# A change to a kernel

A Trainium2 kernel in Tile for eight cores. Each change is traced through the code before it is run; then its result is given, and at the end why.

## The inputs

From the reference program:

~~~python
kernel_name = 'mk_seq_postln_d1_jaxref_r2_72dee5'
_drawn_inputs = setup_float32
def setup_float32(seed: int=0):
    np.random.seed(seed)
    _w = jnp.asarray
    def _L0_attn_setup():
        import jax, jax.numpy as jnp
        import numpy as np
        D_MODEL = 512
        NUM_HEADS = 16
        B, S = (1, 2048)
        key = jax.random.key(0)
        kx, kq, kk, kv, ko = jax.random.split(key, 5)
        std = (1.0 / D_MODEL) ** 0.5
        def trunc(k):
            return std * jax.random.truncated_normal(k, -3.0, 3.0, (D_MODEL, D_MODEL), dtype=jnp.float32)
        return {'x': jax.random.normal(kx, (B, S, D_MODEL), dtype=jnp.float32), 'W_Q': trunc(kq), 'W_K': trunc(kk), 'W_V': trunc(kv), 'W_O': trunc(ko)}
    _L0_attn_in = _L0_attn_setup()
    def _L0_ffn_setup():
        import jax, jax.numpy as jnp
        import numpy as np
        B, S, D, E = (2, 1024, 512, 8)
        key = jax.random.key(0)
        ks = jax.random.split(key, 5)
        x = jax.random.normal(ks[0], (B, S, D), dtype=jnp.float32)
        router_w = jax.random.normal(ks[1], (E, D), dtype=jnp.float32) * 0.02
        router_b = jnp.zeros((E,), dtype=jnp.float32)
        expert_w = jax.random.normal(ks[2], (E, D, D), dtype=jnp.float32) * 0.02
        expert_b = jnp.zeros((E, D), dtype=jnp.float32)
        return {'x': x, 'router_w': router_w, 'router_b': router_b, 'expert_w': expert_w, 'expert_b': expert_b}
    _L0_ffn_in = _L0_ffn_setup()
    _d = {'L0_attn_x': _L0_attn_in['x'], 'L0_attn_W_Q': _L0_attn_in['W_Q'], 'L0_attn_W_K': _L0_attn_in['W_K'], 'L0_attn_W_V': _L0_attn_in['W_V'], 'L0_attn_W_O': _L0_attn_in['W_O'], 'L0_ffn_router_w': _L0_ffn_in['router_w'], 'L0_ffn_router_b': _L0_ffn_in['router_b'], 'L0_ffn_expert_w': _L0_ffn_in['expert_w'], 'L0_ffn_expert_b': _L0_ffn_in['expert_b']}
    _x0 = _d['L0_attn_x']
    _d['L0_attn_x'] = jax.random.normal(jax.random.fold_in(jax.random.key(0), 1), (8, 1024, 512), dtype=_x0.dtype)
    del _x0
    return _d
def setup_float32(seed=0):
    import zlib
    import numpy as np
    out = dict(_drawn_inputs(seed))
    spreads = {'L0_ffn_router_b': (0.0, 0.1), 'L0_ffn_expert_b': (0.0, 0.347)}
    factors = {}
    for name, (base, spread) in spreads.items():
        noise = np.random.default_rng([zlib.crc32(name.encode()), seed]).standard_normal(out[name].shape)
        drawn = base * np.exp(spread * noise) if base else spread * noise
        out[name] = jnp.asarray(drawn.astype(out[name].dtype))
    for name, factor in factors.items():
        out[name] = (out[name] * factor).astype(out[name].dtype)
    return out
def setup_inputs():
    return {k: jnp.asarray(v).astype(jnp.bfloat16) for k, v in setup_float32(0).items()}
~~~

## The kernel

This version passes the check below.

~~~python
from collections import deque
from contextlib import ExitStack
from concourse import mybir
import concourse.bass as bass
from concourse.libnrt import ArmIdentity
from concourse.replica_groups import get_dma_mask_from_physical
ALL = ("core_a", "core_b", "hbm")
def input_shard_spec():
    return {
        "L0_ffn_expert_w": (ALL, None, None),
    }
GROUPS = [(0, 1, 2, 3), (4, 5)]
GOF = {t: g for g, ts in enumerate(GROUPS) for t in ts}
NGS = [len(ts) + 7 for ts in GROUPS]
NG = max(NGS)
PER = [1.3, 1.3, 1.3, 1.7, 1.8]
FLAG = 6
LO, HI = 1e-15, 1e15
BLOCKS = [(0, 256), (256, 256), (512, 256), (768, 128), (896, 128)]
BY_LOGICAL = {a.logical: a for a in (ArmIdentity(k, n=128) for k in range(128))}
def mask_to_0(arm, r):
    base = arm.logical - arm.logical % 8
    return get_dma_mask_from_physical(int(BY_LOGICAL[base + r]), int(BY_LOGICAL[base]))
def kernel(tc, ins, outs):
    nc = tc.nc
    bf = mybir.dt.bfloat16
    f32 = mybir.dt.float32
    ACT = mybir.ActivationFunctionType
    ALU = mybir.AluOpType
    AX = mybir.AxisListType
    out = outs[0]
    x = ins["L0_attn_x"]
    W = [ins["L0_attn_W_" + c] for c in "QKVO"]
    rw, rb = ins["L0_ffn_router_w"], ins["L0_ffn_router_b"]
    ew, eb = ins["L0_ffn_expert_w"], ins["L0_ffn_expert_b"]
    NT = 8
    groups = [list(range(8))]
    with ExitStack() as st:
        cst = st.enter_context(tc.sbuf_pool(name="cst", bufs=1))
        wk = st.enter_context(tc.sbuf_pool(name="wk", bufs=2))
        pp = st.enter_context(tc.sbuf_pool(name="pp", bufs=3))
        ps_s = st.enter_context(tc.psum_pool(name="ps_s", bufs=5))
        ps_m = st.enter_context(tc.psum_pool(name="ps_m", bufs=3))
        dr = st.enter_context(tc.tile_pool(name="dr", bufs=1, space=bass.MemoryType.DRAM))
        ident = cst.tile([128, 128], bf, name="ident")
        ones = cst.tile([128, 128], bf, name="ones")
        desc = cst.tile([128, 8], f32, name="desc")
        mhalf = cst.tile([128, 1], f32, name="mhalf")
        i32 = mybir.dt.int32
        trii = cst.tile([128, 128], bf, name="trii")
        tri = cst.tile([128, 128], bf, name="tri")
        thr = cst.tile([128, 8, 4], f32, name="thr")
        low = cst.tile([128, 8, 8], f32, name="low")
        tix = cst.tile([128, NG, 8], f32, name="tix")
        ohall = cst.tile([128, NT, 8], bf, name="ohall")
        wall = cst.tile([128, NT], f32, name="wall")
        ohpad = cst.tile([128, 2, 128], bf, name="ohpad")
        ebp = cst.tile([128, 512], bf, name="ebp")
        rbb = cst.tile([128, 8], bf, name="rbb")
        xn = cst.tile([128, NT, 512], bf, name="xn")
        wn = cst.tile([128, 4, 4, 512], bf, name="wn")
        en = cst.tile([128, 4, 512], bf, name="en")
        xv = x.rearrange("b (t p) d -> p b t d", p=128)
        def wv(i):
            return W[i].rearrange("(t p) d -> p t d", p=128)
        nc.scalar.dma_start(out=wn[:, 0], in_=wv(0))
        nc.scalar.dma_start(out=wn[:, 2], in_=wv(2))
        for arm in tc.SwitchCoreId([mybir.EngineType.SP], n=128):
            mine = xv[:, arm.logical % 8]
            nc.sync.dma_start(out=xn[:, 0:2], in_=mine[:, 0:2])
            nc.sync.dma_start(out=wn[:, 1], in_=wv(1))
            nc.sync.dma_start(out=xn[:, 2:NT], in_=mine[:, 2:NT])
        nc.sync.dma_start(out=wn[:, 3], in_=wv(3))
        nc.sync.dma_start(out=en[:], in_=ew[0].rearrange("(t p) d -> p t d", p=128))
        rwn = cst.tile([8, 512], bf, name="rwn")
        nc.sync.dma_start(out=rwn[:], in_=rw[:, :])
        nc.vector.memset(ebp[:], 0.0)
        nc.sync.dma_start(out=ebp[0:8, :], in_=eb[:, :])
        nc.sync.dma_start(out=rbb[:], in_=rb[:].unsqueeze(0).to_broadcast([128, 8]))
        zer = cst.tile([128, 512], bf, name="zer")
        nc.vector.memset(zer[:], 0.0)
        nc.vector.memset(ones[:], 1.0)
        nc.vector.memset(mhalf[:], -0.5)
        nc.gpsimd.affine_select(out=ident[:], in_=ones[:], pattern=[[-1, 128]], compare_op=ALU.is_equal, fill=0.0, base=0, channel_multiplier=1)
        nc.vector.memset(ohpad[:], 0.0)
        nc.gpsimd.affine_select(out=tri[:], in_=ones[:], pattern=[[1, 128]], compare_op=ALU.is_gt, fill=0.0, base=0, channel_multiplier=-1)
        nc.gpsimd.affine_select(out=trii[:], in_=ones[:], pattern=[[1, 128]], compare_op=ALU.is_ge, fill=0.0, base=0, channel_multiplier=-1)
        nc.vector.memset(low[:], 1.0)
        nc.gpsimd.affine_select(out=low[:], in_=low[:], pattern=[[1, 8], [-1, 8]], compare_op=ALU.is_gt, fill=0.0, base=0, channel_multiplier=0)
        nc.gpsimd.iota(thr[:], pattern=[[0, 8], [128, 4]], base=0, channel_multiplier=0, allow_small_or_imprecise_dtypes=True)
        nc.gpsimd.iota(tix[:], pattern=[[1, NG], [0, 8]], base=0, channel_multiplier=0, allow_small_or_imprecise_dtypes=True)
        nc.gpsimd.iota(desc[:], pattern=[[-1, 8]], base=8, channel_multiplier=0, allow_small_or_imprecise_dtypes=True)
        xT = cst.tile([128, 4, 1024], bf, name="xT")
        wT = cst.tile([128, 4, 4, 512], bf, name="wT")
        eT = cst.tile([128, 4, 512], bf, name="eT")
        eTall = cst.tile([128, 8, 2048], bf, name="eTall")
        rwT = cst.tile([128, 4, 8], bf, name="rwT")
        QK = cst.tile([128, 4, 2, 1024], bf, name="QK")
        V = cst.tile([128, NT, 16, 33], bf, name="V")
        nc.vector.memset(V[:, :, :, 32:33], 1.0)
        rcall = cst.tile([128, NT, 16], f32, name="rcall")
        x1 = cst.tile([128, NT, 512], bf, name="x1")
        gat = [dr.tile([8, 128, 512], bf, name=f"gat{t}")[:].rearrange("r p f -> p r f") for t in range(3)]
        gat += [wn[:, 0:2].rearrange("p a b f -> p (a b) f"), wn[:, 2:4].rearrange("p a b f -> p (a b) f")]
        gat += [cst.tile([128, 8, 514 if t == FLAG else 512], bf, name=f"gat{t}")[:] for t in range(5, 8)]
        nc.vector.memset(gat[FLAG][:, :, 512:514], 0.0)
        xs = [dr.tile([n * 128, 512], bf, name=f"xs{g}") for g, n in enumerate(NGS)]
        ys = [dr.tile([n * 128, 512], bf, name=f"ys{g}") for g, n in enumerate(NGS)]
        xg0 = cst.tile([128, NGS[0], 512], bf, name="xg0")
        yg = xn
        sloti = cst.tile([128, NT], i32, name="sloti")
        tei = [cst.tile([128, n], i32, name=f"tei{g}") for g, n in enumerate(NGS)]
        evac = [0]
        def copy_alt(o, i):
            evac[0] += 1
            if evac[0] % 2:
                nc.vector.tensor_copy(o, i)
            else:
                nc.scalar.copy(o, i)
        def transpose4(dst, srcs, cp):
            p = ps_m.tile([128, 4, 128], bf, name="tp", tag="m")
            for j, s in enumerate(srcs):
                nc.tensor.transpose(p[:, j], s, ident[:])
            cp(dst, p[:])
        def do_xT(t, cp):
            transpose4(xT[:, :, t * 128:(t + 1) * 128], [xn[:, t, c * 128:(c + 1) * 128] for c in range(4)], cp)
        def do_wT(i, c, cp):
            transpose4(wT[:, i, c].rearrange("p (t o) -> p t o", t=4), [wn[:, i, t, c * 128:(c + 1) * 128] for t in range(4)], cp)
        def do_qk(hg, t0, n, cp):
            for i0 in range(0, n, 256):
                pq = ps_m.tile([128, 2, 256], f32, name="pq", tag="m")
                ts = slice(t0 + i0, t0 + i0 + 256)
                for i in range(2):
                    for c in range(4):
                        nc.tensor.matmul(pq[:, i], wT[:, i, c, hg * 128:(hg + 1) * 128], xT[:, c, ts], start=c == 0, stop=c == 3)
                cp(QK[:, hg, :, ts], pq[:])
        def do_v(t, cp):
            pv = ps_m.tile([128, 512], f32, name="pv", tag="m")
            for c in range(4):
                nc.tensor.matmul(pv[:], xT[:, c, t * 128:(t + 1) * 128], wT[:, 2, c], start=c == 0, stop=c == 3)
            cp(V[:, t, :, 0:32], pv[:].rearrange("p (h d) -> p h d", h=16))
        vcp = nc.vector.tensor_copy
        order = ExitStack()
        order.enter_context(tc.manual_schedule(engines={mybir.EngineType.PE, mybir.EngineType.SP, mybir.EngineType.Pool}))
        for t in range(2):
            do_xT(t, copy_alt)
        for i in range(2):
            for c in range(4):
                do_wT(i, c, copy_alt)
        for hg in range(4):
            do_qk(hg, 0, 256, vcp)
        for c in range(4):
            do_wT(2, c, copy_alt)
        for t in range(2):
            do_v(t, vcp)
        with tc.collective(replica_groups=groups, shared_outs=[eTall[:]] + gat, sems=NT + 1) as cc:
            def expert_bcast():
                inc = cc.remote_dma_broadcast_einops(eTall[:], eT[:].rearrange("p c o -> p (c o)"), remote_sem=cc.sems[NT], repeat="R p f -> S p R f")
                cc.wait_inc(cc.sems[NT], inc, acquire=[eTall[:]])
            def do_eT(c):
                transpose4(eT[:, c].rearrange("p (t o) -> p t o", t=4), [en[:, t, c * 128:(c + 1) * 128] for t in range(4)], vcp)
            def do_rwT():
                p = ps_m.tile([128, 4, 8], bf, name="tpr", tag="m")
                for c in range(4):
                    nc.tensor.transpose(p[:, c], rwn[:, c * 128:(c + 1) * 128], ident[0:8, 0:8])
                vcp(rwT[:], p[:])
            def layernorm(dst, h, on_act=False):
                st6 = wk.tile([128, 6], f32, name="st6")
                mv = wk.tile([128, 2], f32, name="mv")
                rs = wk.tile([128, 1], f32, name="rs")
                nc.vector.bn_stats(st6[:], h)
                nc.vector.bn_aggr(mv[:], st6[:])
                nc.vector.tensor_scalar_add(rs[:], mv[:, 1:2], 1e-5)
                nc.gpsimd.tensor_tensor(rs[:], rs[:], mhalf[:], op=ALU.pow)
                if on_act:
                    nb = wk.tile([128, 1], f32, name="nb")
                    nc.vector.scalar_tensor_tensor(nb[:], mv[:, 0:1], -1.0, rs[:], op0=ALU.mult, op1=ALU.mult)
                    nc.scalar.activation(dst, h, ACT.Identity, bias=nb[:], scale=rs[:])
                else:
                    nc.vector.tensor_scalar(dst, h, mv[:, 0:1], rs[:], op0=ALU.subtract, op1=ALU.mult)
            yns = {}
            state = {"tail": False}
            def post_yT(t):
                yT = wk.tile([128, 4, 128], bf, name="yT")
                transpose4(yT[:], [yns[t][:, c * 128:(c + 1) * 128] for c in range(4)], vcp)
                state[t] = dict(yT=yT)
            def post_o(t):
                yT = state[t]["yT"]
                po = ps_m.tile([128, 512], f32, name="po", tag="m")
                for c in range(4):
                    nc.tensor.matmul(po[:], yT[:, c], wT[:, 3, c], start=c == 0, stop=c == 3)
                h = wk.tile([128, 512], f32, name="h")
                nc.vector.tensor_add(h[:], po[:], xn[:, t])
                layernorm(x1[:, t], h[:])
            def post_x1T(t):
                x1T = wk.tile([128, 4, 128], bf, name="x1T", bufs=3)
                transpose4(x1T[:], [x1[:, t, c * 128:(c + 1) * 128] for c in range(4)], vcp)
                state[t]["x1T"] = x1T
            def post_router(t):
                x1T = state[t]["x1T"]
                pl = ps_m.tile([128, 8], f32, name="pl", tag="m")
                for c in range(4):
                    nc.tensor.matmul(pl[:], x1T[:, c], rwT[:, c], start=c == 0, stop=c == 3)
                lg = wk.tile([128, 8], f32, name="lg")
                lmax = wk.tile([128, 1], f32, name="lmax")
                nlm = wk.tile([128, 1], f32, name="nlm")
                ex = wk.tile([128, 8], f32, name="ex")
                sm = wk.tile([128, 1], f32, name="sm")
                oh = wk.tile([128, 8], f32, name="oh", bufs=3)
                m2 = wk.tile([128, 1], f32, name="m2")
                nc.vector.tensor_add(lg[:], pl[:], rbb[:])
                nc.vector.reduce_max(lmax[:], lg[:], axis=AX.X)
                nc.vector.tensor_scalar_mul(nlm[:], lmax[:], -1.0)
                nc.scalar.activation(ex[:], lg[:], ACT.Exp, bias=nlm[:], accum_out=sm[:])
                nc.vector.scalar_tensor_tensor(oh[:], lg[:], lmax[:], desc[:], op0=ALU.is_ge, op1=ALU.mult)
                nc.vector.reduce_max(m2[:], oh[:], axis=AX.X)
                if t in GOF:
                    nc.vector.tensor_scalar(ohall[:, t], oh[:], m2[:], None, op0=ALU.is_equal)
                else:
                    nc.vector.tensor_scalar(oh[:], oh[:], m2[:], None, op0=ALU.is_equal)
                nc.vector.reciprocal(wall[:, t:t + 1], sm[:])
                state[t].update(oh=oh)
            def post_ohT(t):
                op = ohpad[:, t % 2]
                nc.vector.tensor_copy(op[:, 0:8], ohall[:, t] if t in GOF else state[t]["oh"][:])
                pt = ps_m.tile([128, 128], bf, name="pt", tag="m")
                nc.tensor.transpose(pt[:], op, ident[:])
                ohT = wk.tile([128, 128], bf, name="ohT", bufs=8)
                vcp(ohT[:], pt[:])
                state[t]["ohT"] = ohT
            def post_bias(t, dense=False):
                ohT = state[t]["ohT"]
                pb = ps_s.tile([128, 512], f32, name="s") if state["tail"] else ps_m.tile([128, 512], f32, name="pb", tag="m")
                nc.tensor.matmul(pb[:], ohT[:], ebp[:], start=True, stop=dense or t not in GOF)
                if t in GOF and not dense:
                    nc.tensor.matmul(pb[:], ident[:], yg[:, t], start=False, stop=True)
                    state[t]["acc"] = pb
                else:
                    acc = wk.tile([128, 512], f32, name="acc", bufs=1)
                    vcp(acc[:], pb[:])
                    state[t]["acc"] = acc
            def post_expert(t, e):
                x1T, acc, oh = state[t]["x1T"], state[t]["acc"], state[t]["oh"]
                pe = ps_s.tile([128, 512], f32, name="s") if t == 7 else ps_m.tile([128, 512], f32, name="pe", tag="m")
                for c in range(4):
                    nc.tensor.matmul(pe[:], x1T[:, c], eTall[:, e, c * 512:(c + 1) * 512], start=c == 0, stop=c == 3)
                nc.vector.scalar_tensor_tensor(acc[:], pe[:], oh[:, e:e + 1], acc[:], op0=ALU.mult, op1=ALU.add)
            def unsafe_rows(ot):
                ok = wk.tile([128, 128], bf, name="ok", bufs=1)
                cn = wk.tile([128, 1], f32, name="cn", bufs=1)
                rc = rcall[:].rearrange("p t h -> p (t h)")
                nc.vector.tensor_scalar(ok[:], rc, LO, None, op0=ALU.is_ge)
                nc.vector.scalar_tensor_tensor(ok[:], rc, HI, ok[:], op0=ALU.is_le, op1=ALU.mult)
                nc.vector.tensor_reduce(cn[:], ok[:], axis=AX.X, op=ALU.add)
                nc.vector.tensor_scalar(ot[:, 512:514], cn[:].to_broadcast([128, 2]), -1.0, 128.0, op0=ALU.mult, op1=ALU.add)
            def any_unsafe():
                fs = wk.tile([128, 1], f32, name="fs", bufs=1)
                fb = wk.tile([128, 1], bf, name="fb", bufs=1)
                fi = wk.tile([128, 1], i32, name="fi", bufs=1)
                nc.vector.tensor_reduce(fs[:], gat[FLAG][:, 1:8, 512], axis=AX.X, op=ALU.add)
                nc.vector.tensor_add(fb[:], fs[:], state["ot", FLAG][:, 512:513])
                pf = ps_m.tile([128, 1], f32, name="pf", tag="m")
                nc.tensor.matmul(pf[:], ones[:], fb[:], start=True, stop=True)
                vcp(fi[:], pf[:])
                return nc.values_load(fi[0:1, 0:1], min_val=0, max_val=1 << 20, skip_runtime_bounds_check_because="a sum of at most 131072 counts")
            def safe_attention(t):
                yns[t] = wk.tile([128, 512], bf, name="yn", bufs=4)
                PT = xT[:, 0:1].rearrange("p a (k q) -> p (a k) q", q=128)
                n = (t + 1) * 128
                sc = float(32 ** -0.5)
                for h in range(16):
                    r, hg = h % 4 * 32, h // 4
                    mx = wk.tile([128, 2], f32, name="mx", bufs=1)
                    nb = wk.tile([128, 1], f32, name="nbs", bufs=1)
                    rc = wk.tile([128, 1], f32, name="rc", bufs=1)
                    P = pp.tile([128, 4, 512], bf, name="P")
                    hs = []
                    for i, c0 in enumerate(range(0, n, 512)):
                        w = min(512, n - c0)
                        s = ps_s.tile([128, 512], f32, name="s")
                        nc.tensor.matmul(s[:, 0:w], QK[r:r + 32, hg, 0, t * 128:t * 128 + 128], QK[r:r + 32, hg, 1, c0:c0 + w], start=True, stop=True, tile_position=(r, 0))
                        hh = wk.tile([128, 512], f32, name="h")
                        vcp(hh[:, 0:w], s[:, 0:w])
                        if c0 + w == n:
                            v = hh[:, w - 128:w]
                            nc.gpsimd.affine_select(out=v, in_=v, pattern=[[-1, 128]], compare_op=ALU.is_ge, fill=-3.0e38, base=0, channel_multiplier=1)
                        nc.vector.reduce_max(mx[:, i:i + 1], hh[:, 0:w], axis=AX.X)
                        hs.append((i, w, hh))
                    if len(hs) == 2:
                        nc.vector.tensor_tensor(mx[:, 0:1], mx[:, 0:1], mx[:, 1:2], op=ALU.max)
                    nc.vector.tensor_scalar_mul(nb[:], mx[:, 0:1], -sc)
                    for i, w, hh in hs:
                        nc.scalar.activation(P[:, i, 0:w], hh[:, 0:w], ACT.Exp, bias=nb[:], scale=sc)
                    for k0 in range(0, t + 1, 4):
                        m = min(4, t + 1 - k0)
                        p = ps_m.tile([128, 4, 128], bf, name="tp", tag="m")
                        for k in range(m):
                            nc.tensor.transpose(p[:, k], P[:, k0 // 4, k * 128:k * 128 + 128], ident[:])
                        vcp(PT[:, k0:k0 + m], p[:, 0:m])
                    y = ps_m.tile([128, 33], f32, name="y", tag="m")
                    for k in range(t + 1):
                        nc.tensor.matmul(y[:], PT[:, k], V[:, k, h], start=k == 0, stop=k == t)
                    nc.vector.reciprocal(rc[:], y[:, 32:33])
                    nc.vector.tensor_scalar(yns[t][:, h * 32:h * 32 + 32], y[:, 0:32], rc[:], None, op0=ALU.mult)
            def safe_path():
                with tc.For_i(0, 8) as b:
                    nc.sync.dma_start(out=xn[:], in_=xv[:, bass.ds(b, 1)].rearrange("p b t d -> p (b t) d"))
                    for t in range(NT):
                        do_xT(t, vcp)
                    for hg in range(4):
                        do_qk(hg, 0, 1024, vcp)
                    for t in range(NT):
                        do_v(t, vcp)
                    for t in range(NT):
                        safe_attention(t)
                        post_yT(t)
                        post_o(t)
                        post_x1T(t)
                        post_router(t)
                        if t in GOF:
                            vcp(state[t]["oh"][:], ohall[:, t])
                        post_ohT(t)
                        post_bias(t, True)
                        for e in range(8):
                            post_expert(t, e)
                        ot = wk.tile([128, 512], bf, name="ot", bufs=3)
                        h2 = wk.tile([128, 512], f32, name="h")
                        nc.vector.scalar_tensor_tensor(h2[:], state[t]["acc"][:], wall[:, t:t + 1], x1[:, t], op0=ALU.mult, op1=ALU.add)
                        layernorm(ot[:], h2[:])
                        nc.sync.dma_start(out=out[bass.ds(b, 1), t * 128:t * 128 + 128, :].rearrange("b p d -> (b p) d"), in_=ot[:])
            def post_final(t):
                if t == FLAG:
                    ot = cst.tile([128, 514], bf, name="otf")
                    unsafe_rows(ot)
                else:
                    ot = wk.tile([128, 512], bf, name="ot", bufs=3)
                text = ot[:, 0:512]
                h2 = wk.tile([128, 512], f32, name="h")
                nc.vector.scalar_tensor_tensor(h2[:], state[t]["acc"][:], wall[:, t:t + 1], x1[:, t], op0=ALU.mult, op1=ALU.add)
                layernorm(text, h2[:], state["tail"])
                for arm in tc.SwitchCoreId([mybir.EngineType.Pool], n=128):
                    r = arm.logical % 8
                    if r == 0:
                        cc.wait_inc(cc.sems[t], sum(mask_to_0(arm, k).bit_count() for k in range(1, 8)), acquire=[gat[t][:, 1:8]])
                    else:
                        to = BY_LOGICAL[arm.logical - r]
                        cc.remote_dma(gat[t][:, r], ot[:], remote_sem=cc.sems[t], pid=to.pa.pnc, routing_id=arm.pa.rid, dma_engine_mask=mask_to_0(arm, r))
                state["ot", t] = ot
            def post_store(t):
                for arm in tc.SwitchCoreId([mybir.EngineType.SP], n=128):
                    if arm.logical % 8 == 0:
                        nc.sync.dma_start(out=out[0, t * 128:t * 128 + 128, :], in_=state["ot", t][:, 0:512])
                        nc.sync.dma_start(out=out[1:8, t * 128:t * 128 + 128, :].rearrange("r p f -> p r f"), in_=gat[t][:, 1:8, 0:512])
            def dispatch(g):
                ts = GROUPS[g]
                n, ng = len(ts), NGS[g]
                a, b = ts[0], ts[-1] + 1
                cum = ps_m.tile([128, n + 1, 8], f32, name="cum", tag="m")
                for t in range(n + 1):
                    if t < n:
                        nc.tensor.matmul(cum[:, t], tri[:], ohall[:, a + t], start=t == 0, stop=True, skip_group_check=True)
                    for u in range(t):
                        nc.tensor.matmul(cum[:, t], ones[:], ohall[:, a + u], start=False, stop=t == n and u == n - 1, skip_group_check=True)
                cnt = wk.tile([128, 8, 4], f32, name="cnt", bufs=1)
                T = wk.tile([128, 8], f32, name="T", bufs=1)
                S8 = wk.tile([128, 8, 8], f32, name="S8", bufs=1)
                S = wk.tile([128, 8], f32, name="S", bufs=1)
                En = wk.tile([128, 8], f32, name="En", bufs=1)
                S128 = wk.tile([128, 8], f32, name="S128", bufs=1)
                sl = wk.tile([128, 4, 8], f32, name="sl", bufs=1)
                slot = wk.tile([128, 4], f32, name="slot", bufs=1)
                ti = wk.tile([128, NG, 8], f32, name="ti", bufs=1)
                te = wk.tile([128, NG], f32, name="te", bufs=1)
                nc.vector.tensor_tensor(cnt[:], cum[:, n].unsqueeze(2).to_broadcast([128, 8, 4]), thr[:], op=ALU.is_gt)
                nc.vector.tensor_reduce(T[:], cnt[:], axis=AX.X, op=ALU.add)
                nc.vector.tensor_tensor(S8[:], T[:].unsqueeze(1).to_broadcast([128, 8, 8]), low[:], op=ALU.mult)
                nc.vector.tensor_reduce(S[:], S8[:], axis=AX.X, op=ALU.add)
                nc.vector.tensor_scalar_mul(S128[:], S[:], 128.0)
                nc.vector.tensor_tensor(sl[:, 0:n], cum[:, 0:n], S128[:].unsqueeze(1).to_broadcast([128, n, 8]), op=ALU.add)
                nc.vector.tensor_tensor(sl[:, 0:n], sl[:, 0:n], ohall[:, a:b], op=ALU.mult)
                nc.vector.tensor_reduce(slot[:, 0:n], sl[:, 0:n], axis=AX.X, op=ALU.add)
                nc.vector.tensor_scalar_min(sloti[:, a:b], slot[:, 0:n], float(ng * 128 - 1))
                sc = []
                for t in ts:
                    i = nc.gpsimd.indirect_dma_start(out=xs[g][:, :], out_offset=bass.IndirectOffsetOnAxis(ap=sloti[:, t:t + 1], axis=0), in_=x1[:, t], in_offset=None)
                    for k in sc:
                        tc.declare_no_dep(i.ins, k.ins, reason="the scatters write distinct rows")
                    sc.append(i)
                state["sc", g] = sc
                nc.vector.tensor_add(En[:], S[:], T[:])
                nc.vector.tensor_tensor(ti[:, 0:ng], En[:].unsqueeze(1).to_broadcast([128, ng, 8]), tix[:, 0:ng], op=ALU.is_le)
                nc.vector.tensor_reduce(te[:, 0:ng], ti[:, 0:ng], axis=AX.X, op=ALU.add)
                nc.vector.tensor_scalar_min(te[:, 0:ng], te[:, 0:ng], 7.0)
                nc.vector.tensor_copy(tei[g][:], te[:, 0:ng])
            def gload(g):
                ng = NGS[g]
                parts = [(xg0[:, 0:2], 0, 2), (xg0[:, 2:6], 2, 6), (xg0[:, 6:ng], 6, ng)] if g == 0 else [(xT[:].rearrange("p a (b f) -> p (a b) f", f=512), 0, 8), (en[:], 8, ng)]
                for buf, a, b in parts:
                    ld = nc.sync.dma_start(out=buf[:, 0:b - a], in_=xs[g][a * 128:b * 128, :].rearrange("(i p) d -> p i d", p=128))
                    for k in state["sc", g]:
                        tc.add_manual_dep(ld.ins, k.ins.name, mybir.DependencyInfo(mybir.DependencyClass.Sync, mybir.DependencyReason.DATA), reason="reads the scattered rows")
                    for i in range(a, b):
                        state["xg", g, i] = buf[:, i - a]
            def greg(g, i):
                state["reg", g, i] = nc.values_load(
                    tei[g][0:1, i:i + 1], engines=(mybir.EngineType.PE,), min_val=0, max_val=7,
                    skip_runtime_bounds_check_because="a count of expert ends clamped to 7")
            def gx(g, i):
                xgT = wk.tile([128, 4, 128], bf, name="xgT", bufs=2)
                transpose4(xgT[:], [state["xg", g, i][:, c * 128:(c + 1) * 128] for c in range(4)], nc.scalar.copy if state["tail"] else vcp)
                state["g", g, i] = xgT
            def gm(g, i):
                xgT = state["g", g, i]
                r = state["reg", g, i]
                pe = ps_m.tile([128, 512], f32, name="pe", tag="m")
                for c in range(4):
                    nc.tensor.matmul(pe[:], xgT[:, c], eTall[:, bass.ds(r, 1), c * 512:(c + 1) * 512].rearrange("p a f -> p (a f)"), start=c == 0, stop=c == 3)
                ysb = wk.tile([128, 512], bf, name="ysb", bufs=8)
                nc.scalar.copy(ysb[:], pe[:])
                nc.gpsimd.dma_start(out=ys[g][i * 128:(i + 1) * 128, :], in_=ysb[:])
            def combine(g):
                for t in GROUPS[g]:
                    nc.gpsimd.indirect_dma_start(out=yg[:, t], out_offset=None, in_=ys[g][:, :], in_offset=bass.IndirectOffsetOnAxis(ap=sloti[:, t:t + 1], axis=0))
            def zero_xs():
                for g, n in enumerate(NGS):
                    nc.sync.dma_start(out=xs[g][:, :].rearrange("(i p) d -> p i d", p=128), in_=zer[:].unsqueeze(1).to_broadcast([128, n, 512]))
            def item(cost, f, *a):
                return cost, lambda: f(*a)
            done = set()
            def proj(f, *a):
                f(*a)
                done.add((f, *a[:2]))
            def l_proj(q0):
                t = q0 // 128
                return ([item(0.3, proj, do_xT, t, vcp), item(0.3, proj, do_xT, t + 1, vcp), item(1.05, proj, do_qk, 0, q0, 256, vcp),
                         item(1.05, proj, do_v, t, vcp), item(1.05, proj, do_v, t + 1, vcp)]
                        + [item(1.05, proj, do_qk, hg, q0, 256, copy_alt if q0 < 768 else vcp) for hg in range(1, 4)])
            def need(*key):
                while key not in done:
                    c, f = fill.popleft()
                    f()
                    clk[0] += c
            def chain_of(q0, nq, *end):
                ts = range(q0 // 128, (q0 + nq) // 128)
                return ([[item(0.3, post_yT, t) for t in ts], [item(1.05, post_o, t) for t in ts]] + ([[]] if nq > 128 else [])
                        + [[item(0.3, post_x1T, t) for t in ts], [item(0.2, post_router, t) for t in ts], [item(0.07, post_ohT, t) for t in ts] + list(end)])
            def l_group(g):
                r = [item(0.3, gx, g, 0)]
                for i in range(NGS[g]):
                    if i + 1 < NGS[g]:
                        r.append(item(0.3, gx, g, i + 1))
                    if i + 4 < NGS[g]:
                        r.append(item(0.1, greg, g, i + 4))
                    r.append(item(1.05, gm, g, i))
                return r
            def l_out(ts):
                r = []
                for t in ts:
                    r.append(item(0.35, post_bias, t))
                    if t not in GOF:
                        r += [item(1.05, post_expert, t, e) for e in range(8)]
                    r.append(item(0, post_final, t))
                    r.append(item(0, post_store, t))
                return r
            chain = deque()
            fill = deque()
            lazy = []
            clk = [0.0]
            def lazily(delay, items):
                lazy.extend((clk[0] + delay, c, f) for c, f in items)
            def consume(budget, stage=True):
                todo = deque(chain.popleft() if stage and chain else ())
                while todo or budget > 0:
                    late = next((v for v in lazy if v[0] <= clk[0]), None)
                    if todo:
                        c, f = todo.popleft()
                    elif fill:
                        c, f = fill.popleft()
                    elif late:
                        lazy.remove(late)
                        _, c, f = late
                    else:
                        return
                    f()
                    budget -= c
                    clk[0] += c
            def start(g):
                dispatch(g)
                gload(g)
                lazily(6, [item(0.1, greg, g, i) for i in range(4)])
                lazily(12, l_group(g) + [item(0, finish, g)])
            def finish(g):
                combine(g)
                lazy[0:0] = [(clk[0] + 7, c, f) for c, f in l_out(GROUPS[g])]
            def av(q0, nq, hg, yp, kts, Ps, last):
                nkt, nqt = (q0 + nq) // 128, nq // 128
                for kt in kts:
                    if kt > 1:
                        need(do_v, kt, vcp)
                for i, kt in enumerate(kts):
                    o0 = max(0, kt * 128 - q0)
                    for h in range(4):
                        for a in range(o0 // 128, nqt):
                            nc.tensor.matmul(yp[:, a, h], Ps[:, h, i * nq + a * 128 - o0:i * nq + a * 128 - o0 + 128], V[:, kt, hg * 4 + h],
                                             start=kt == 0 and h == 0 and a == 0, stop=kt == nkt - 1 or (a == 0 and nqt == 2 and kt == nkt - 2), skip_group_check=True)
                if last:
                    t0 = q0 // 128
                    rc = rcall[:, t0:t0 + nqt, hg * 4:hg * 4 + 4].unsqueeze(3)
                    nc.vector.reciprocal(rc, yp[:, :, :, 32:33])
                    for a in range(nqt):
                        nc.vector.tensor_tensor(yns[t0 + a][:, hg * 128:(hg + 1) * 128].rearrange("p (h d) -> p h d", h=4), yp[:, a, :, 0:32],
                                                rcall[:, t0 + a, hg * 4:hg * 4 + 4].unsqueeze(2).to_broadcast([128, 4, 32]), op=ALU.mult)
            fill.extend(l_proj(256) + [item(0, zero_xs)] + [item(0.3, do_wT, 3, c, vcp) for c in range(4)] + [item(0.3, do_rwT)])
            fill.extend(l_proj(512) + [item(0.3, do_eT, c) for c in range(4)] + [item(0, expert_bcast)] + l_proj(768))
            pend = None
            for bi, (q0, nq) in enumerate(BLOCKS):
                kpu = 512 // nq
                nkt = (q0 + nq) // 128
                nqt = nq // 128
                def after_first(b):
                    end = {1: [item(0.5, start, 0)], 2: [item(0.5, start, 1)]}
                    end.update({b: [item(0, lambda t=t: lazily(0, l_out((t,))))] for b, t in ((3, 6), (4, 7))})
                    stages = chain_of(*BLOCKS[b], *end.get(b, ()))
                    for i, v in enumerate(stages):
                        if i < len(chain):
                            chain[i] = chain[i] + v
                        else:
                            chain.append(v)
                per = PER[bi]
                for a in range(nqt):
                    yns[q0 // 128 + a] = wk.tile([128, 512], bf, name="yn", bufs=4)
                for hg in range(4):
                    yp = None
                    for k0 in range(0, nkt, kpu):
                        kts = list(range(k0, min(nkt, k0 + kpu)))
                        ss = []
                        if q0:
                            need(do_qk, hg, q0 // 256 * 256)
                        for h in range(4):
                            s = ps_s.tile([128, 512], f32, name="s")
                            ss.append(s)
                        n = 0
                        for i, kt in enumerate(kts):
                            o0 = max(0, kt * 128 - q0)
                            n = i * nq + nq - o0
                            for h in range(4):
                                r = h * 32
                                nc.tensor.matmul(ss[h][:, i * nq:n], QK[r:r + 32, hg, 1, kt * 128:(kt + 1) * 128],
                                                 QK[r:r + 32, hg, 0, q0 + o0:q0 + nq], start=True, stop=True, tile_position=(r, 0))
                        Ps = pp.tile([128, 4, 512], bf, name="P")
                        for h in range(4):
                            nc.scalar.activation(Ps[:, h, 0:n], ss[h][:, 0:n], ACT.Exp, scale=float(32 ** -0.5))
                        for i, kt in enumerate(kts):
                            if kt * 128 >= q0:
                                v = Ps[:, :, i * nq:i * nq + 128]
                                if i == 1 and nq == 256:
                                    nc.gpsimd.affine_select(out=v, in_=v, pattern=[[0, 4], [1, 128]], compare_op=ALU.is_ge, fill=0.0, base=0, channel_multiplier=-1)
                                else:
                                    nc.vector.tensor_tensor(v, v, trii[:].unsqueeze(1).to_broadcast([128, 4, 128]), op=ALU.mult)
                        c = clk[0]
                        clk[0] += 1.0
                        consume(per)
                        clk[0] = max(clk[0], c + 2.1)
                        if pend is not None:
                            av(*pend)
                        if bi and hg == 0 and k0 == 0:
                            after_first(bi - 1)
                        if yp is None:
                            yp = ps_m.tile([128, nqt, 4, 33], f32, name="yp", tag="m")
                        pend = (q0, nq, hg, yp, kts, Ps, kts[-1] == nkt - 1)
            av(*pend)
            after_first(4)
            state["tail"] = True
            while chain or lazy:
                c = clk[0]
                consume(2.4)
                clk[0] = max(clk[0], c + 1.0)
            unsafe = any_unsafe()
            order.close()
        with tc.If(unsafe):
            safe_path()
~~~

## The check

Each version is built for the chip and then run in the instruction-level simulator with its race detector on. The run must end, and the outputs must be finite and agree with the reference within bounds. A version can fail by a data race, a semaphore race, a deadlock, NaN or inf, wrong values, a read of memory that it has not written, or a refusal by the build. The simulator fills memory that was never written with NaN and refuses most reads of bytes that still belong to an earlier tile. Tile gives a tile its slot at its first write; tiles of one tag take their slots in the order in which the code first writes them, while other ready work may be reordered; a deadlock over slots is found when the kernel is built. The race detector takes semaphore waits and drains, with what follows from them, as order. Queue order serves between TensorE's matmuls and transposes, except in the row-tile case below; on another engine it does not order a compute instruction's write after an earlier compute instruction's read, whatever the distance. It also counts as data races, when nothing orders them, two engines on one PSUM bank and 32-partition quadrant, reads included; two matmuls from different row tiles of one tiling mode into one bank and quadrant; and two Pool instructions in which different Q7 cores both read or both write the same 16 partitions, the cores being counted from each operand's start partition. A wait on an engine's compute instruction covers its earlier compute instructions. Most reads of SBUF or PSUM bytes last written under another tensor's name are refused, padding included.

## Change 1, to the kernel above

~~~diff
--- before.py
+++ after.py
@@ -14,6 +14,7 @@
 NGS = [len(ts) + 7 for ts in GROUPS]
 NG = max(NGS)
 PER = [1.3, 1.3, 1.3, 1.7, 1.8]
+TAIL = [1.0, 4.2, 1.0, 3.2, 1.0, 2.4]
 FLAG = 6
 LO, HI = 1e-15, 1e15
 BLOCKS = [(0, 256), (256, 256), (512, 256), (768, 128), (896, 128)]
@@ -172,12 +173,14 @@
                 nc.vector.bn_aggr(mv[:], st6[:])
                 nc.vector.tensor_scalar_add(rs[:], mv[:, 1:2], 1e-5)
                 nc.gpsimd.tensor_tensor(rs[:], rs[:], mhalf[:], op=ALU.pow)
+                last = None
                 if on_act:
                     nb = wk.tile([128, 1], f32, name="nb")
-                    nc.vector.scalar_tensor_tensor(nb[:], mv[:, 0:1], -1.0, rs[:], op0=ALU.mult, op1=ALU.mult)
+                    last = nc.vector.scalar_tensor_tensor(nb[:], mv[:, 0:1], -1.0, rs[:], op0=ALU.mult, op1=ALU.mult)
                     nc.scalar.activation(dst, h, ACT.Identity, bias=nb[:], scale=rs[:])
                 else:
                     nc.vector.tensor_scalar(dst, h, mv[:, 0:1], rs[:], op0=ALU.subtract, op1=ALU.mult)
+                return last
             yns = {}
             state = {"tail": False}
             def post_yT(t):
@@ -257,7 +260,8 @@
                 fs = wk.tile([128, 1], f32, name="fs", bufs=1)
                 fb = wk.tile([128, 1], bf, name="fb", bufs=1)
                 fi = wk.tile([128, 1], i32, name="fi", bufs=1)
-                nc.vector.tensor_reduce(fs[:], gat[FLAG][:, 1:8, 512], axis=AX.X, op=ALU.add)
+                first = nc.vector.tensor_reduce(fs[:], gat[FLAG][:, 1:8, 512], axis=AX.X, op=ALU.add)
+                tc.add_manual_dep(first.ins, state["ln", 7].ins.name, mybir.DependencyInfo(mybir.DependencyClass.NoSync, mybir.DependencyReason.SCHED_ONLY), reason="not ahead of the last rows")
                 nc.vector.tensor_add(fb[:], fs[:], state["ot", FLAG][:, 512:513])
                 pf = ps_m.tile([128, 1], f32, name="pf", tag="m")
                 nc.tensor.matmul(pf[:], ones[:], fb[:], start=True, stop=True)
@@ -337,7 +341,12 @@
                 text = ot[:, 0:512]
                 h2 = wk.tile([128, 512], f32, name="h")
                 nc.vector.scalar_tensor_tensor(h2[:], state[t]["acc"][:], wall[:, t:t + 1], x1[:, t], op0=ALU.mult, op1=ALU.add)
-                layernorm(text, h2[:], state["tail"])
+                state["ln", t] = layernorm(text, h2[:], state["tail"])
+                state["ot", t] = ot
+                lazily(1.5, [item(0, post_send, t)])
+                lazily(4.0, [item(0, post_store, t)])
+            def post_send(t):
+                ot = state["ot", t]
                 for arm in tc.SwitchCoreId([mybir.EngineType.Pool], n=128):
                     r = arm.logical % 8
                     if r == 0:
@@ -345,7 +354,6 @@
                     else:
                         to = BY_LOGICAL[arm.logical - r]
                         cc.remote_dma(gat[t][:, r], ot[:], remote_sem=cc.sems[t], pid=to.pa.pnc, routing_id=arm.pa.rid, dma_engine_mask=mask_to_0(arm, r))
-                state["ot", t] = ot
             def post_store(t):
                 for arm in tc.SwitchCoreId([mybir.EngineType.SP], n=128):
                     if arm.logical % 8 == 0:
@@ -417,7 +425,7 @@
                     nc.tensor.matmul(pe[:], xgT[:, c], eTall[:, bass.ds(r, 1), c * 512:(c + 1) * 512].rearrange("p a f -> p (a f)"), start=c == 0, stop=c == 3)
                 ysb = wk.tile([128, 512], bf, name="ysb", bufs=8)
                 nc.scalar.copy(ysb[:], pe[:])
-                nc.gpsimd.dma_start(out=ys[g][i * 128:(i + 1) * 128, :], in_=ysb[:])
+                nc.sync.dma_start(out=ys[g][i * 128:(i + 1) * 128, :], in_=ysb[:])
             def combine(g):
                 for t in GROUPS[g]:
                     nc.gpsimd.indirect_dma_start(out=yg[:, t], out_offset=None, in_=ys[g][:, :], in_offset=bass.IndirectOffsetOnAxis(ap=sloti[:, t:t + 1], axis=0))
@@ -460,7 +468,6 @@
                     if t not in GOF:
                         r += [item(1.05, post_expert, t, e) for e in range(8)]
                     r.append(item(0, post_final, t))
-                    r.append(item(0, post_store, t))
                 return r
             chain = deque()
             fill = deque()
@@ -490,7 +497,7 @@
                 lazily(6, [item(0.1, greg, g, i) for i in range(4)])
                 lazily(12, l_group(g) + [item(0, finish, g)])
             def finish(g):
-                combine(g)
+                lazily(2.5, [item(0, combine, g)])
                 lazy[0:0] = [(clk[0] + 7, c, f) for c, f in l_out(GROUPS[g])]
             def av(q0, nq, hg, yp, kts, Ps, last):
                 nkt, nqt = (q0 + nq) // 128, nq // 128
@@ -573,7 +580,7 @@
             state["tail"] = True
             while chain or lazy:
                 c = clk[0]
-                consume(2.4)
+                consume(TAIL[5 - len(chain)] if chain else 2.4)
                 clk[0] = max(clk[0], c + 1.0)
             unsafe = any_unsafe()
             order.close()
~~~

### Trace

1. Hunks in order.
 - `TAIL`: six floats, no memory touched.
 - `layernorm` returns `last`: the DVE `nb` instruction with `on_act`, otherwise `None`.
 - `any_unsafe`: a NoSync edge from the `fs` reduce to `state["ln", 7]`.
 - `post_final`: its Pool arms move into `post_send`, queued `lazily(1.5)`; the store is queued `lazily(4.0)`. Touches tag `ot` (bufs=3), `cc.sems[t]`, `gat[t]`.
 - `gm`: the `ys` write moves from the Pool queue to SP.
 - `l_out` loses the store item.
 - `finish`: `combine(g)` becomes `lazily(2.5, ...)`; touches `yg` (= `xn`), `ys`, `sloti`.
 - The tail budget becomes `TAIL[5 - len(chain)]`.

2. TAIL index. Block 4 has 8 trips. `after_first(3)` runs in the first and leaves 5 stages (nq=128, so no `[[]]`); the other 7 trips pop them. `after_first(4)` then adds 5. Lengths 5,4,3,2,1 give indices 0..4. In range; closed.

3. `last` being `None`: `state["ln", 7]` comes from `post_final(7)`. `l_out((7,))` is queued only by the last stage of `after_first(4)`, hence after `state["tail"] = True`. So `on_act` is true and `last` is an instruction. The loop `while chain or lazy` empties both before `any_unsafe`. The edge points at earlier-traced work; closed.

4. `nc.sync.dma_start(out=ys..., in_=ysb[:])`: bf16 SBUF to bf16 DRAM with no cast, legal on SP. The gather reads `ys` as a Tile tensor, so its RAW dependency is tracked whenever it is traced after the write. Closed.

5. Does the deferred `combine` still precede `post_bias`, which reads `yg[:, t]`? `consume` takes the first entry of `lazy` that is due, after stages and `fill`. `finish` appends `combine` at the end but puts `l_out` at the front with +7. The clock has to be run by hand.
 - Block 0 ends at 11.2, block 1 at 32.94.
 - `fill` is empty after trip 5 of block 2, at 47.54. `start(0)` runs in trip 7 at 50.78: `l_group(0)` is due at 62.78. Block 2 ends at 62.24.
 - In block 3, `start(1)` runs in trip 7 at 80.63: its gregs are due at 86.63, `l_group(1)` at 92.63. Block 3 ends at 85.33, with gm7 of group 0 next.
 - Block 4: trip 1 ends at 88.73, trip 2 at 92.43, with gm10 done. In trip 3, after `post_o(6)`, the clock is 94.48 and `finish(0)` runs: `combine(0)` is due at 96.98 at the end of the list, `l_out(0)` at 101.48 at the front.

6. Between them stand four gregs and all of `l_group(1)`, already due (92.63) and costing about 12.65. Trips 3, 4 and 5 take the gregs and group 1 through gm2 and end at 102.03. In trip 6 the `ohT` stage ends at 103.10, and the first due entry is `post_bias(0)` (101.48). `combine(0)` is still behind group 1.
 - So `nc.tensor.matmul(pb[:], ident[:], yg[:, t], ...)` for t=0..3 is traced while `yg` still holds the loaded `x`. Tile's RAW tracking follows traced order, so those rows get the input in place of expert output. That would be finite wrong values, if the kernel builds.

7. What about slots of `ot`? In that trip 6 the items are `post_bias(0)`, `post_final(0)`, up to `post_final(3)`, back to back, from 103.45 to 104.50. Each queues its `post_send` at the end of `lazy` (due 104.95, 105.30, 105.65, 106.0) and its store (107.45 on). Ahead of them: the rest of group 1, `finish(1)`, `combine(0)`, and `l_out((6,))`, queued at 103.10.
 - `ot = wk.tile([128, 512], bf, name="ot", bufs=3)`: t=0,1,2 take the three slots. The fourth, ot(3), can be written only after a slot is released. ot(0) is released after its accessors: `cc.remote_dma(gat[t][:, r], ot[:], ...)` on Pool and `post_store(0)` on SP, both traced later. t=6 uses `otf` in `cst` and does not matter here.

8. Can ot(3) simply wait? DVE is not among the manual engines, so other DVE work may pass. Pool is: `manual_schedule(engines={PE, SP, Pool})`, so Pool keeps traced order. What does Pool run before `post_send(0)`? Continue the clock.
 - Trip 6 ends at 104.90; trips 7 and 8 take gm3..gm6 and end at 112.10.
 - Tail, budget 1.0: yT(7), gx8, gm7; 113.75.
 - Budget 4.2: `post_o(7)` with its pow on Pool, gm8 (115.85), `finish(1)` (`l_out` of t=4,5 due at 122.85 at the front, `combine(1)` at the end), `combine(0)`, `post_bias(6)`, two experts; 118.30.
 - Budget 1.0: x1T(7), third expert; 119.65.
 - Budget 3.2: router(7), experts four to six; 123.0.
 - Budget 1.0: ohT(7) to 123.07; now `l_out` of (4,5) is due at the front: `post_bias(4)`, `post_final(4)`, `post_bias(5)`, `post_final(5)`. Two experts and `post_final(6)` still precede `post_send(0)`.

9. So Pool's traced order holds the pow of `post_final(4)` and that of `post_final(5)` before `post_send(0)`. The pow works on `rs = wk.tile([128, 1], f32, name="rs")`, bufs=2 from `wk`.
 - rs(f3) is read by the DVE instruction that writes ot(3): `nc.vector.tensor_scalar(dst, h, mv[:, 0:1], rs[:], ...)`. It stays live until ot(3) has a slot.
 - rs(o7) is freed by the write of x1[:, 7]. Taking the most favourable allocation, rs(f4) gets that slot.
 - rs(f4) is read by `nc.scalar.activation(dst, h, ACT.Identity, bias=nb[:], scale=rs[:])`, which writes ot(4). ot(4) is first written after ot(3) and needs another released slot, so rs(f4) is live too.
 - rs(f5) then finds no slot, and its pow cannot run. Pool is held there, before `post_send(0)`.

10. The cycle: pow(f5) waits for rs, rs for ot(3) or ot(4), those for release of ot(0..2), that for `post_send(0)` on Pool, which stands behind pow(f5). The two `h` slots (h2(f3), h2(f4)) are held in the same way. Could an earlier send break it? All four sends sit behind `l_out((6,))` in `lazy`, and two experts (2.1) remain, while the (4,5) items are at the front; closed as a cycle.

11. Remaining places. The semaphore counts in `post_send` are unchanged; only their position moves. `l_out(1)` shows step 6's fault again: `post_bias(4)` precedes `combine(1)`.

12. Ranking. The slot cycle of step 10 is met at build time, on any allocation of the two `rs` slots, because Pool's order is fixed. The stale `yg` of step 6 would give wrong values later, but only in a kernel that was built. The forecast is a deadlock found by the build, with wrong values as the fallback if slots were freed in some other way.

Verdict before the run: it deadlocks (chance of passing: 2 in 100).

### Result

The version deadlocked.

~~~text
concourse.bass_interp.DeadlockException: Deadlock detected!
Tile ot_3097 (needed by I-3107, InstTensorScalarPtr from kernel.py::182) is waiting for a slot of tag 'ot' (without tag= or offset=, a tile's tag is its name) of pool 'wk' (bufs=3); all of that tag's slots are held by ot_3055, ot_3069, ot_3083.
Tile h_3443 (needed by I-3444, InstTensorScalarPtr from kernel.py::343) is waiting for a slot of tag 'h' (without tag= or offset=, a tile's tag is its name) of pool 'wk' (bufs=2); all of that tag's slots are held by h_3098, h_3427.
Tile acc_4142 (needed by I-4143, InstTensorCopy from kernel.py::243) is waiting for a slot of tag 'acc' (without tag= or offset=, a tile's tag is its name) of pool 'wk' (bufs=1); all of that tag's slots are held by acc_3353.
Tile s_4162 (needed by I-4163, InstMatmult from kernel.py::249) is waiting for a slot of tag 's' (without tag= or offset=, a tile's tag is its name) of pool 'ps_s' (bufs=5); all of that tag's slots are held by s_3439, s_4140, s_4144, s_4150, s_4156.
If the tiles on a line above must be live at the same time, raise bufs= for their tag or give some of them another tag.
Core 0, ins I-3438, InstActivation from kernel.py::180 deadlocked waiting for instruction I-3107, InstTensorScalarPtr from kernel.py::182 to start in instruction I-3438
Core 0, ins I-3448, InstBNStats from kernel.py::172 deadlocked waiting for instruction I-3444, InstTensorScalarPtr from kernel.py::343 to complete in instruction I-3448
Core 0, ins I-3449, InstBNStatsAggregate from kernel.py::173 deadlocked waiting for instruction I-3448, InstBNStats from kernel.py::172 to complete in instruction I-3449
Core 0, ins I-3450, InstTensorScalarPtr from kernel.py::174 deadlocked waiting for instruction I-3449, InstBNStatsAggregate from kernel.py::173 to complete in instruction I-3450
Core 0, ins I-3451, InstTensorTensor from kernel.py::175 deadlocked waiting for instruction I-3450, InstTensorScalarPtr from kernel.py::174 to complete in instruction I-3451
[cut]
~~~

## Trying a fix

Steps 7 to 10 found the deadlock: ot_3097 is ot(3), ot_3055/3069/3083 are ot(0..2), I-3438 writes ot(4), h_3443 holds back f5 and its pow I-3451. Step 6's stale yg needs mending too: combine must be traced before l_out, old sends and stores before a fourth ot.

~~~diff
--- before.py
+++ after.py
@@ -338,4 +338,8 @@
                     unsafe_rows(ot)
                 else:
+                    state["ots"] = state.get("ots", []) + [t]
+                    for k in state["ots"][:-3]:
+                        post_send(k)
+                        post_store(k)
                     ot = wk.tile([128, 512], bf, name="ot", bufs=3)
                 text = ot[:, 0:512]
@@ -344,7 +348,9 @@
                 state["ln", t] = layernorm(text, h2[:], state["tail"])
                 state["ot", t] = ot
-                lazily(1.5, [item(0, post_send, t)])
-                lazily(4.0, [item(0, post_store, t)])
+                lazy[0:0] = [(clk[0] + 1.5, *item(0, post_send, t)), (clk[0] + 4.0, *item(0, post_store, t))]
             def post_send(t):
+                if ("send", t) in done:
+                    return
+                done.add(("send", t))
                 ot = state["ot", t]
                 for arm in tc.SwitchCoreId([mybir.EngineType.Pool], n=128):
@@ -356,4 +362,7 @@
                         cc.remote_dma(gat[t][:, r], ot[:], remote_sem=cc.sems[t], pid=to.pa.pnc, routing_id=arm.pa.rid, dma_engine_mask=mask_to_0(arm, r))
             def post_store(t):
+                if ("store", t) in done:
+                    return
+                done.add(("store", t))
                 for arm in tc.SwitchCoreId([mybir.EngineType.SP], n=128):
                     if arm.logical % 8 == 0:
@@ -498,6 +507,5 @@
                 lazily(12, l_group(g) + [item(0, finish, g)])
             def finish(g):
-                lazily(2.5, [item(0, combine, g)])
-                lazy[0:0] = [(clk[0] + 7, c, f) for c, f in l_out(GROUPS[g])]
+                lazy[0:0] = [(clk[0] + 2.5, *item(0, combine, g))] + [(clk[0] + 7, c, f) for c, f in l_out(GROUPS[g])]
             def av(q0, nq, hg, yp, kts, Ps, last):
                 nkt, nqt = (q0 + nq) // 128, nq // 128
~~~

Every accessor of the tile three places back in tag ot is now traced before the next ot tile, so the traced order itself frees the slots. Combine stands ahead of its l_out items and is due earlier, so yg holds expert output. No memory is added. The risk is another slot or PSUM conflict from the changed positions of sends, stores and gathers in the tail, hidden so far by the first deadlock; it looks small. Chance of passing: 82 in 100.

The patched version passed the check.

The pass confirms that the build no longer deadlocks and that the outputs agree; the patched version was not run on a chip. No run tested the `combine` hunk alone, so step 6's fault is not proven. The patch cures the slot fault. It gives up part of the delay: `post_final(3)`, at 104.50, forces `post_send(0)` (due 104.95) and `post_store(0)` (due 107.45), while by the trace's clock the sends and stores that later `ot` tiles would force have come due and been traced before those tiles.

## Why change 1 failed

The rule is the Tile slot rule printed with the check, joined to the fixed Pool order of `manual_schedule`: a slot must not depend on a release that stands, in a held queue, behind work waiting for that slot. In the passing kernel each send stood inside `post_final` and each store followed as the next item, so old `ot` tiles were released before a fourth was written.

On a chip. The build stops while the instructions are being ordered, so no program exists and nothing reaches a chip.

The trace in hindsight. Steps 7 to 10 decided it: three `ot` slots, late sends, and Pool held at the `pow` of `post_final(5)`. Step 9 put the hold on `rs`; the message names tag `h`, which step 10 gave as the second holder, and I-3450, which writes `rs`, is not reached.

The stale `yg` of step 6 was not run: the build stopped first, and the patched version traces `combine` ahead of its `l_out`.

To carry over. When the last reader of a pooled tile is moved to a later point of a manually ordered queue, count how many tiles of that tag, and of the tags feeding them, are written before that reader in traced order against `bufs`.
